# A change to a kernel

A Trainium2 kernel in raw Bass. Each change is traced through the code before it is run; then its result is given, and at the end why.

## The inputs

From the reference program:

~~~python
kernel_name = 'mk_audio_tower_d2_tok_audfeat1024_r4_10583d'
~~~

The reference program's inputs, by name, type and shape:

~~~text
x: float32 [64, 64, 256]
L0_tok_W1: float32 [1024, 256]
L0_tok_b1: float32 [256]
L0_tok_W2: float32 [256, 256]
L0_tok_b2: float32 [256]
L0_attn_w_q: float32 [256, 256]
L0_attn_w_k: float32 [256, 256]
L0_attn_w_v: float32 [256, 256]
L0_attn_w_o: float32 [256, 256]
L0_ffn_w_gate: float32 [256, 8]
L0_ffn_w_expert: float32 [256, 256]
L0_ffn_b_expert: float32 [256]
L1_attn_phazor_real: float32 [256]
L1_attn_phazor_imag: float32 [256]
L1_attn_phazor_init_real: float32 [256]
L1_attn_phazor_init_imag: float32 [256]
L1_attn_last_conv_real: float32 [256]
L1_attn_last_conv_imag: float32 [256]
L1_ffn_Wg: float32 [256, 8]
L1_ffn_W1: float32 [8, 256, 512]
L1_ffn_W2: float32 [8, 256, 512]
L1_ffn_W3: float32 [8, 512, 256]
~~~

## The kernel

This version passes the check below. Parts that the changes do not touch are left out, as marked.

~~~python
from contextlib import ExitStack
import concourse.bass as bass
from concourse import mybir
F32 = mybir.dt.float32
BF16 = mybir.dt.bfloat16
I32 = mybir.dt.int32
ALU = mybir.AluOpType
ACT = mybir.ActivationFunctionType
AX = mybir.AxisListType.X
def audio_tower_kernel(
    nc, x, W1, b1, W2, b2, w_q, w_k, w_v, w_o, w_gate, w_expert, b_expert,
    ph_re, ph_im, pi_re, pi_im, lc_re, lc_im, Wg, M1, M2, M3, out,
):
    P = 128
    B, V, T_IN = x.shape
    DM = W1.shape[1]
    CH = DM // P
    STRIDE = 8
    L = T_IN // STRIDE
    NTOK = B * L
    TILES = NTOK // P
    TS = 4
    STEPS = TILES // TS
    SB = B // STEPS
    SN = TS * P
    BT = P // L
    NH = 16
    HD = DM // NH
    DBLK = DM // 32
    VW = HD + 1
# ... lines 31 to 38 left out
    EARLY = 2 * TS
    FIRST = TILES - TS
    FULL_EARLY, FULL = ((2 * n * P - E * (P - 1) + P - 1) // P for n in (EARLY, FIRST))
# ... lines 42 to 46 left out
    assert L == 32 and BT == TS and HD == 16 and STEPS == 4 and SLOTS % 2 == 1 and FULL % 2 == 1
    xs = nc.dram_tensor("mixture_rows_in", [NTOK, DM], F32, kind="Internal").ap()
# ... lines 49 to 52 left out
    with ExitStack() as ctx:
# ... lines 54 to 90 left out
        H = sb("H", [P, TILES, DM])
# ... lines 92 to 97 left out
        qtok = sb("qtok", [P, TS, DM])
        ktok = sb("ktok", [P, 2, TS * DM])
        head_mask = sb("head_mask", [P, 2])
        head_sum = sb("head_sum", [P, P // HD])
        vtok = sb("vtok", [P, TS, NH, VW])
        QT = sb("QT", [P, TS, DBLK, 32])
        KT = sb("KT", [P, TS, DBLK, 64])
        Eb = sb("Eb", [P, 2, NH, 32])
        PT = sb("PT", [P, 2, NH, 32])
        O = [sb(f"O{u}", [P, TS, DM]) for u in range(2)]
# ... lines 108 to 111 left out
        VX_W = BT * TS * NH * VW
# ... lines 113 to 118 left out
        Vx = part(M1s, 0, BT * TS * NH * VW).rearrange("p (b t h n) -> p b t h n", b=BT, t=TS, h=NH)
# ... lines 120 to 122 left out
        uR = [part(ktok, u * CH * SN, CH * SN) for u in range(2)]
        uI = part(qtok, 0, CH * SN)
# ... lines 125 to 127 left out
        bias_part = part(O[0], 0, 2 * DM).bitcast(BF16).rearrange("p (a b d) -> p a b d", a=2, b=2)
# ... lines 129 to 151 left out
        N3_of = [N3[:]] * (STEPS - 2) + [part(m, 0, TS * DM).rearrange("p (t d) -> p t d", t=TS) for m in (QT, Eb)]
        sil = part(QT, 0, 2 * HID).rearrange("p (u n) -> p u n", u=2)
        yrow = part(O[0], 0, 4 * DM).rearrange("p (u d) -> p u d", u=4)
# ... lines 155 to 159 left out
        SB1, SD, SE = stats("in"), stats("att"), stats("ssm")
        SR = SB1
        mx = sb("mx", [P, 2, NH])
        nm1 = sb("nm1", [P, TS])
        rec = sb("rec", [P, TS, NH])
# ... lines 165 to 190 left out
        psum = ctx.enter_context(nc.psum_tensor("psum", [P, 8, 512], F32))
        bank = [psum[:, i, :] for i in range(8)]
# ... lines 193 to 204 left out
        g_const, g_pow, g_input_im, g_turned, v_state_re, v_state_im = (
            sem(n) for n in "g_const g_pow g_input_im g_turned v_state_re v_state_im".split())
        g_decay = sem("g_decay")
        v_tile, v_dst, v_ssm_added = (sem(n) for n in "v_tile v_dst v_ssm_added".split())
        v_chain, v_ask, v_batch_in, v_xq_rows, v_batch_att, v_oq_rows = (
            sem(n) for n in "v_chain v_ask v_batch_in v_xq_rows v_batch_att v_oq_rows".split())
        v_att_added, v_norm2, v_scales, v_qk, v_less_max, v_probsT = (
            sem(n) for n in "v_att_added v_norm2 v_scales v_qk v_less_max v_probsT".split())
        v_att_rows, v_abs_sum, v_ternary, v_ssm_out, v_mask = (
            sem(n) for n in "v_att_rows v_abs_sum v_ternary v_ssm_out v_mask".split())
# ... lines 215 to 221 left out
        p_abs_sum, p_ternaryT, p_layer1, p_layer2, p_batch_in, p_xqT = (
            sem(n) for n in "p_abs_sum p_ternaryT p_layer1 p_layer2 p_batch_in p_xqT".split())
        p_qkv, p_scores, p_values, p_batch_att, p_oqT, p_proj = (
            sem(n) for n in "p_qkv p_scores p_values p_batch_att p_oqT p_proj".split())
        p_norm2T, p_expert, p_places, p_places2, p_norm3T, p_ssm_rows = (
            sem(n) for n in "p_norm2T p_expert p_places p_places2 p_norm3T p_ssm_rows".split())
# ... lines 228 to 231 left out
        a_norm3, a_norm4, a_ternaryT, a_pad, a_hidden, a_xqT = (
            sem(n) for n in "a_norm3 a_norm4 a_ternaryT a_pad a_hidden a_xqT".split())
        a_qkv, a_exp, a_oqT, a_norm2T, a_norm3T, a_norm4T = (
            sem(n) for n in "a_qkv a_exp a_oqT a_norm2T a_norm3T a_norm4T".split())
        a_pair_gate, a_gate, a_decay, a_slotT, a_silu, a_actT = (
            sem(n) for n in "a_pair_gate a_gate a_decay a_slotT a_silu a_actT".split())
        a_slot_out, a_embed, a_expert, a_k_masked, a_part = (
            sem(n) for n in "a_slot_out a_embed a_expert a_k_masked a_part".split())
# ... lines 240 to 242 left out
        def wait(eng, s, n):
            if n > 0:
                eng.wait_ge(s, n)
        def done(slot, lag):
            return max(0, min(STEPS, slot - lag + 1))
        def together_of(i):
            return i - (D_LAG - B_LAG) + 1
        NORM2_ACT = 2
        def step_of(slot, lag):
            i = slot - lag
            return i if 0 <= i < STEPS else None
        LAGS = range(6)
        A_LAG, B_LAG, C_LAG, D_LAG, N_LAG, S_LAG = LAGS
        SLOTS_OF_STEPS = STEPS + C_LAG
        @block.sync
        def _(sp):
# ... lines 259 to 282 left out
            sp.wait_ge(g_const, 20)
            sp.dma_start(acc[NTOK:NTOK + P, :], zeros).then_inc(d_zero, 16)
            for i in range(STEPS):
                sp.wait_ge(a_qkv, TS * (i + 1))
                if i > 0:
                    sp.wait_ge(p_values, BT * i)
                for b in range(BT):
# ... lines 290 to 299 left out
            sp.wait_ge(p_values, BT * STEPS)
            sp.wait_ge(p_layer2, TS * STEPS)
            sp.dma_start(M1s[:], M1.rearrange("e (c p) h -> p e c h", p=P)).then_inc(d_moe, 16)
            for i in range(STEPS):
# ... lines 304 to 306 left out
                sp.dma_start(acc_tiles[:, TS * i:TS * (i + 1), :], H[:, TS * i:TS * (i + 1), :]).then_inc(d_acc[i], 16)
# ... lines 308 to 313 left out
        def _(pool):
            gp = nc.gpsimd
            gp.iota(row_no[:], pattern=[[1, P]], base=0, channel_multiplier=0,
                    allow_small_or_imprecise_dtypes=True).then_inc(g_const, 1)
            for t, v in ((ident_b, 0.0), (ident, 0.0), (tri_b, 1.0), (batch_mean, 1.0 / L), (ones_e, 1.0),
                         (ones, 1.0), (ones_b, 1.0), (mhalf, -0.5), (mask2, 0.0), (zeros, 0.0)):
                gp.memset(t if t is zeros else t[:], v).then_inc(g_const, 1)
            gp.iota(rank_w[:], pattern=[[-1, E]], base=E, channel_multiplier=0,
                    allow_small_or_imprecise_dtypes=True).then_inc(g_const, 1)
            gp.iota(slot_no[:], pattern=[[1, SLOTS]], base=0, channel_multiplier=0,
                    allow_small_or_imprecise_dtypes=True).then_inc(g_const, 1)
            pool.wait_ge(g_const, 13)
            for t in (ident_b, ident):
                gp.affine_select(out=t[:], in_=t[:], compare_op=ALU.not_equal, fill=1.0, base=0,
                                 pattern=[[-1, P]], channel_multiplier=1).then_inc(g_const, 1)
            gp.affine_select(out=tri_b[:], in_=tri_b[:], compare_op=ALU.is_ge, fill=0.0, base=0,
                             pattern=[[1, P]], channel_multiplier=-1).then_inc(g_const, 1)
            bm = batch_mean[:].rearrange("p (a b) -> p a b", b=L)
            gp.affine_select(out=bm, in_=bm, compare_op=ALU.is_ge, fill=0.0, base=0,
                             pattern=[[-L, BT], [0, L]], channel_multiplier=1).then_inc(g_const, 1)
            pool.wait_ge(g_const, 17)
            gp.affine_select(out=bm, in_=bm, compare_op=ALU.is_ge, fill=0.0, base=L - 1,
                             pattern=[[L, BT], [0, L]], channel_multiplier=-1).then_inc(g_const, 1)
            gp.memset(vtok[:], 1.0).then_inc(g_const, 1)
            gp.memset(Vx, 0.0).then_inc(g_const, 1)
            gp.iota(row_p[:], pattern=[[0, 1]], base=0, channel_multiplier=1,
                    allow_small_or_imprecise_dtypes=True).then_inc(g_const, 1)
            gp.iota(tile_no[:], pattern=[[0, 2], [1, TILES]], base=1, channel_multiplier=0,
                    allow_small_or_imprecise_dtypes=True).then_inc(g_const, 1)
            gp.iota(unread[:], pattern=[[-NTOK, 2]], base=NTOK + P, channel_multiplier=1,
                    allow_small_or_imprecise_dtypes=True).then_inc(g_const, 1)
            gp.iota(expert_no[:], pattern=[[1, E]], base=0, channel_multiplier=0,
                    allow_small_or_imprecise_dtypes=True).then_inc(g_const, 1)
# ... lines 347 to 354 left out
            def table(a):
                return a.rearrange("p c (a l) -> p c a l", a=1).to_broadcast([P, CH, SB, L])
# ... lines 357 to 367 left out
            for slot in range(SLOTS_OF_STEPS):
                iA, iB, iC, iD, iN, iS = (step_of(slot, lag) for lag in LAGS)
                if iA == 0:
# ... lines 371 to 377 left out
                if iB is not None:
                    power(SB1["rstd"][:], SB1["ve"][:])
                if iD is not None:
                    power(SD["rsb"][:], SD["bve"][:])
                if iB is not None:
                    power(SB1["rsb"][:], SB1["bve"][:])
                if iS is not None:
                    pool.wait_ge(v_qk, STEPS)
                    input_im(iS)
                if iN is not None:
                    wait(pool, a_norm3, TS * iN)
# ... lines 389 to 410 left out
            def fetch(j):
# ... lines 412 to 422 left out
                rows = xs[0:(EARLY if j < FULL_EARLY else FIRST) * P, :] if j < FULL else xs
                gp.indirect_dma_start(xrow[:, j % 2, :], None, rows,
# ... lines 425 to 466 left out
        def _(act):
            a = nc.scalar
            def pad(i):
                act.wait_ge((d_x0, d_x1)[i % 2], 32 * (i // 2 + 1))
                a.activation(xin[64:128, i % 2, :, T_IN - STRIDE:T_IN],
                             xin[64:128, i % 2, :, T_IN - STRIDE - 1:T_IN - STRIDE].to_broadcast([64, SB, STRIDE]),
# ... lines 473 to 492 left out
            def exps(i, batches):
                for b in batches:
                    act.wait_ge(v_less_max, BT * i + b + 1)
                    a.activation(Eb[:, b % 2], Eb[:, b % 2], ACT.Exp).then_inc(a_exp, 1)
            def gate_exp(i):
                act.wait_ge(v_gate_in, i + 1)
                a.activation(r0[:, 3], r0[:, 2], ACT.Exp).then_inc(a_gate, 1)
            def norm(S, i, rows, ready, signal):
                act.wait_ge(ready, i + 1)
                for t in range(TS):
                    a.activation(rows[:, t, :], H[:, TS * i + t, :], ACT.Identity, bias=S["am"][:, t:t + 1],
                                 scale=S["rstd"][:, t:t + 1]).then_inc(signal, 1)
            def att_columns(i):
                act.wait_ge(p_oqT, i + 1)
                wait(act, p_proj, TS * i)
                a.activation(oqT[:].rearrange("p c n -> p (c n)"), bank[3].bitcast(BF16), ACT.Copy).then_inc(a_oqT, 1)
            def att_quant(i):
                act.wait_ge(v_att_scale, i + 1)
                for t in range(TS):
                    r = a.activation(O[i % 2][:, t, :], O[i % 2][:, t, :], ACT.Copy, bias=MAGIC,
                                     scale=SD["s"][:, t:t + 1])
                r.then_inc(a_att_quant, 1)
            def norm2_rows(i):
                act.wait_ge(v_norm2, i + 1)
                for t in range(TS):
                    a.activation(O[i % 2][:, t, :], H[:, TS * i + t, :], ACT.Identity, bias=SD["am"][:, t:t + 1],
                                 scale=SD["rstd"][:, t:t + 1]).then_inc(a_norm2, 1)
            def norm2_columns(i):
                act.wait_ge(p_norm2T, i + 1)
# ... lines 522 to 524 left out
                for t in range(TS):
                    act.wait_ge(p_expert, TS * i + t + 1)
                    a.activation(EO[:, t, :], bank[6 + t % 2][:, 0:DE], ACT.Copy).then_inc(a_expert, 1)
            for slot in range(SLOTS_OF_STEPS):
                iA, iB, iC, iD, iN, iS = (step_of(slot, lag) for lag in LAGS)
                together = iB is not None and iD is not None
                def hidden(c):
                    act.wait_ge(p_layer1, CH * iA + c + 1)
                    wait(act, p_layer2, TS * iA)
                    a.activation(h1T[:, c, :], bank[6 + c], ACT.Relu, bias=b1c[:, c:c + 1]).then_inc(a_hidden, 1)
# ... lines 535 to 546 stand in the diff
                    wait(act, p_expert, TS * done(slot - 1, D_LAG))
                    wait(act, v_xq_rows, iB)
                    for t in range(TS):
                        r = a.activation(x1[:, t, :], H[:, TS * iB + t, :], ACT.Identity, bias=nm1[:, t:t + 1],
                                         scale=SB1["rstd"][:, t:t + 1])
                    r.then_inc(a_norm1, 1)
# ... lines 553 to 559 stand in the diff
                    for t in range(TS):
                        r = a.activation(x1[:, t, :], x1[:, t, :], ACT.Copy, bias=MAGIC, scale=SB1["s"][:, t:t + 1])
                    r.then_inc(a_in_quant, 1)
                def embed(i):
                    for k in range(2):
                        act.wait_ge(p_layer2, TS * i + 2 * (k + 1))
                        r = a.activation(H[:, TS * i + 2 * k:TS * i + 2 * k + 2, :].rearrange("p t d -> p (t d)"),
                                         bank[6 + k], ACT.Copy)
                    r.then_inc(a_embed, 1)
                if iA == 0:
                    embed(0)
                    for c in range(CH):
                        act.wait_ge(p_ternaryT, c + 1)
                        a.activation(WT[:, c].rearrange("p w d -> p (w d)"), bank[4 + c].bitcast(BF16), ACT.Copy
                                     ).then_inc(a_ternaryT, 1)
                if iD is not None:
                    att_columns(iD)
                if iB is not None:
                    act.wait_ge(p_xqT, iB + 1)
                    wait(act, p_qkv, TS * iB)
                    a.activation(xqT[:].rearrange("p c n -> p (c n)"), bank[4].bitcast(BF16), ACT.Copy).then_inc(a_xqT, 1)
                if iA is not None and iA > 0:
# ... lines 582 to 587 stand in the diff
                    wait(act, d_vp, 16 * BT * TS * iB)
                    if iB == 0:
                        act.wait_ge(g_const, 19)
                    for t in range(TS):
                        act.wait_ge(p_qkv, TS * iB + t + 1)
                        qk = bank[(3, 5)[t % 2]]
                        a.activation(qtok[:, t, :], qk[:, 0:DM], ACT.Copy, scale=SB1["sw"][:, 0, t:t + 1])
                        a.activation(ktok[:, 0, DM * t:DM * (t + 1)], qk[:, DM:2 * DM], ACT.Copy,
                                     scale=SB1["sw"][:, 1, t:t + 1])
# ... lines 597 to 603 stand in the diff
                if iN is not None:
                    wait(act, p_norm3T, iN)
                    norm(SE, iN, N3, v_norm3_in, a_norm3)
                    act.wait_ge(p_norm3T, iN + 1)
                    wait(act, v_state_re, iN)
                    wait(act, g_input_im, iN)
                    a.activation(xT3, banks(0), ACT.Copy).then_inc(a_norm3T, 1)
                if iD is not None:
                    wait(act, v_xq_rows, done(slot, B_LAG))
                    if iD >= NORM2_ACT:
# ... lines 614 to 619 left out
                if iB is not None:
                    act.wait_ge(v_qk, iB + 1)
                    kT = ktok[:, 1, :].rearrange("p (t n k) -> p t n k", t=TS, n=DBLK)
                    for h in range(2):
                        r = a.activation(KT[:, :, :, 32 * h:32 * (h + 1)], kT, ACT.Copy, scale=head_mask[:, h:h + 1])
                    r.then_inc(a_k_masked, 1)
# ... lines 626 to 635 left out
            gate_exp(2)
            act.wait_ge(v_probsT, BT * STEPS)
            norm(SR, 0, X4[0], v_norm4_in, a_norm4)
            act.wait_ge(d_vp, 16 * BT * TS * STEPS)
            norm4_columns(0)
            att_quant(STEPS - 1)
            act.wait_ge(p_values, BT * STEPS)
# ... lines 643 to 645 left out
            act.wait_ge(p_scores, BT * STEPS)
# ... lines 647 to 656 left out
            gate_exp(3)
# ... lines 658 to 728 left out
        def _(dve):
            v = nc.vector
            chain = [0]
            def ln(ins):
                chain[0] += 1
                ins.then_inc(v_chain, 1)
            def own():
                dve.wait_ge(v_chain, chain[0])
# ... lines 737 to 751 left out
            dve.wait_ge(g_const, 17)
            ln(v.tensor_reduce(head_sum[:], ident[:].rearrange("p (b d) -> p b d", d=HD), AX, ALU.add))
# ... lines 754 to 788 left out
            ln(v.reciprocal(t[11], t[9]))
# ... lines 790 to 802 left out
            ln(v.reciprocal(wmi[:], wm[:]))
# ... lines 804 to 812 left out
            def ssm_tables():
# ... lines 814 to 820 left out
                while n < L:
                    cn = CT[:, :, n:n + 1].to_broadcast([P, CH, n])
                    sn = ST[:, :, n:n + 1].to_broadcast([P, CH, n])
# ... lines 824 to 834 left out
                bc = lambda k: one(vec[:, k, :]).to_broadcast([P, CH, L])
# ... lines 836 to 855 left out
            def norm_stats(S, rows):
                for t_ in range(TS):
                    ln(v.bn_stats(S["st"][:, t_, :], rows(t_)))
                own()
                for t_ in range(TS):
                    ln(v.bn_aggr(S["mv"][:, t_, :], S["st"][:, t_, :]))
                own()
            def ask_rstd(S):
                ask(v.tensor_scalar(S["ve"][:], S["mv"][:, :, 1], EPS, None, ALU.add))
# ... lines 865 to 867 left out
            def scales(S, rows, weights, later=0):
                ln(v.tensor_reduce(S["am"][:], rows, AX, ALU.max, apply_absolute_value=True))
# ... lines 870 to 875 left out
                ln(v.reciprocal(S["s"][:], S["sa"][:]))
# ... lines 877 to 881 left out
            def minus_max(i, b):
                m = mx[:, b % 2, :]
                s_ = bank[b % 2].rearrange("p (h k) -> p h k", k=32)
                dve.wait_ge(p_scores, BT * i + b + 1)
                ln(v.tensor_reduce(m, s_, AX, ALU.max))
                own()
                wait(dve, v_probsT, BT * i + b - 1)
                v.tensor_tensor(Eb[:, b % 2], s_, m.rearrange("p (h a) -> p h a", a=1).to_broadcast([P, NH, 32]),
                                ALU.subtract).then_inc(v_less_max, 1)
            def turn(i, b):
                dve.wait_ge(a_exp, BT * i + b + 1)
                wait(dve, p_values, BT * i + b - 1)
                v.transpose(PT[:, b % 2].rearrange("p h k -> p (h k)"), Eb[:, b % 2].rearrange("p h k -> p (h k)")
                            ).then_inc(v_probsT, 1)
            te = lambda a_: a_.rearrange("p (t a) -> p t a", a=1).to_broadcast([P, a_.shape[-1], E])
            rw = lambda n_: rank_w[:].rearrange("p (a e) -> p a e", a=1).to_broadcast([P, n_, E])
# ... lines 898 to 910 left out
            tab = lambda a_: a_.rearrange("p c (a l) -> p c a l", a=1).to_broadcast([P, CH, SB, L])
            def top_expert(i):
                dve.wait_ge(a_expert, TS * (i + 1))
                lg0 = EO[:, :, DM:DE]
                best(lg0, rg[:, 0, :], rg[:, 1, :], mask_b[:, TS * i:TS * (i + 1), :], r0[:, 0], r0[:, 1])
                v.tensor_tensor(r0[:, 2], lg0, te(rg[:, 0, :]), ALU.subtract).then_inc(v_gate_in, 1)
            def expert_gate(i, z):
# ... lines 918 to 926 left out
                ln(v.reciprocal(rg[:, 4, :], rg[:, 3, :]))
# ... lines 928 to 930 left out
            def expert_sum(i):
                for t_ in range(TS):
                    n = TS * i + t_
                    r = v.scalar_tensor_tensor(H[:, n, :], EO[:, t_, 0:DM], rg[:, 5, t_:t_ + 1], H[:, n, :],
# ... lines 935 to 937 left out
                norm_stats(SE, lambda t_: H[:, TS * i + t_, :])
                ask_rstd(SE)
# ... lines 940 to 974 left out
            def ssm_added(i, S, rows):
                dve.wait_ge(p_ssm_rows, i + 1)
                hh = H[:, TS * i:TS * (i + 1), :].rearrange("p t d -> p (t d)")
                w = TS * DM // len(rows)
                for n_, r_ in enumerate(rows):
# ... lines 980 to 982 left out
                v.engine_nop().then_inc(v_ssm_added, 1)
                norm_stats(S, lambda t_: H[:, TS * i + t_, :])
                ask_rstd(S)
            def att_stats(i):
                norm_stats(SD, lambda t_: O[i % 2][:, t_, :])
                mean, var = SD["mv"][:, :, 0], SD["mv"][:, :, 1]
                ln(v.tensor_copy(SD["bs"][:, 0, :], mean))
                ln(v.tensor_tensor(SD["st"][:, :, 0], mean, mean, ALU.mult))
                own()
                v.tensor_tensor(SD["bs"][:, 1, :], SD["st"][:, :, 0], var, ALU.add).then_inc(v_batch_att, 1)
            def att_center(i):
# ... lines 994 to 1002 left out
                for t_ in range(TS):
                    ln(v.tensor_scalar(O[i % 2][:, t_, :], O[i % 2][:, t_, :], mu[:, t_:t_ + 1], None, ALU.subtract))
            def att_quant(i):
                dve.wait_ge(a_att_quant, i + 1)
                wait(dve, p_oqT, i)
                v.tensor_scalar(oq[:], O[i % 2][:], MAGIC, 127.0, ALU.subtract, ALU.min).then_inc(v_oq_rows, 1)
            def att_added(i):
                for t_ in range(TS):
                    dve.wait_ge(p_proj, TS * i + 2 * (t_ // 2) + 2)
                    hrow = H[:, TS * i + t_, :]
                    ln(v.scalar_tensor_tensor(hrow, bank[6 + t_ // 2][:, DM * (t_ % 2):DM * (t_ % 2 + 1)],
                                              SD["sw"][:, 0, t_:t_ + 1], hrow, ALU.mult, ALU.add))
                own()
                v.engine_nop().then_inc(v_att_added, 1)
                norm_stats(SD, lambda t_: H[:, TS * i + t_, :])
                ask_rstd(SD)
            def att_norm2(i):
                answered()
                if i >= NORM2_ACT:
                    minus_mean(SD, v_norm2)
                    return
                for t_ in range(TS):
# ... lines 1025 to 1049 stand in the diff
                    att_center(iD)
                    if iB is not None:
                        batch_var(later=1)
                        v.scalar_tensor_tensor(nm1[:], SB1["mv"][:, :, 0], -1.0, SB1["rstd"][:], ALU.mult, ALU.mult
                                               ).then_inc(v_norm1_in, 1)
                    own()
                    scales(SD, Oi[:], [(3, 1.0)])
# ... lines 1057 to 1062 stand in the diff
                if iD is not None and not together:
                    att_quant(iD)
                if iB is not None:
                    if not together:
                        mean, r_ = SB1["mv"][:, :, 0], SB1["rstd"]
                        for t_ in range(TS):
                            ln(v.tensor_scalar(x1[:, t_, :], H[:, TS * iB + t_, :], mean[:, t_:t_ + 1],
                                               r_[:, t_:t_ + 1], ALU.subtract, ALU.mult))
                    dve.wait_ge(p_batch_in, iB + 1)
                    ask(v.tensor_scalar(SB1["bve"][:], bank[2][:, 0:TS], EPS, None, ALU.add))
                    wait(dve, a_qkv, TS * iB)
                    if together:
                        dve.wait_ge(a_norm1, together_of(iB))
                    own()
                    scales(SB1, x1[:], [(0, HD ** -0.5), (1, 1.0), (2, 1.0)])
                    if not together:
                        for t_ in range(TS):
                            ln(v.tensor_scalar(x1[:, t_, :], x1[:, t_, :], SB1["s"][:, t_:t_ + 1], MAGIC,
                                               ALU.mult, ALU.add))
                        own()
                    v.engine_nop().then_inc(v_scales, 1)
                if together:
                    att_quant(iD)
                    dve.wait_ge(a_in_quant, together_of(iB))
                if iB is not None:
                    wait(dve, p_xqT, iB)
                    v.tensor_scalar(xq[:], x1[:], MAGIC, 127.0, ALU.subtract, ALU.min).then_inc(v_xq_rows, 1)
                if iN is not None:
                    expert_added(iN, bank[6])
                if iS is not None:
                    if iS == 0:
                        dve.wait_ge(a_k_masked, STEPS)
                        dve.wait_ge(g_decay, 1 + CH)
                    state_re(iS)
                if iC is not None:
                    turn(iC, 0)
                    turn(iC, 1)
                    minus_max(iC, 2)
                    minus_max(iC, 3)
                if iA is not None and iA + 1 < STEPS:
                    sort_x(iA + 1)
                if iB == 0:
                    ssm_tables()
                if iN is not None:
                    answered()
                    minus_mean(SE, v_norm3_in)
                if iD is not None:
                    att_added(iD)
                if iS is not None:
                    state_im(iS)
                if iC is not None:
                    turn(iC, 2)
# ... lines 1115 to 1146 stand in the diff
            count, F, F_end, F_off, F_at, F_lim = (tb[:, n, :] for n in range(6))
            blocks, used, rest, R_end, R_off, R_at, R_lim, left, W_lim, last_at, F_new, F_skip = (
                tb[:, n, :] for n in range(6, 18))
            def top_two(lo, n, z):
                ts = slice(lo, lo + n)
                here = lg[:, ts, :]
                ln(v.tensor_copy(here, z[:, 0:n * E].rearrange("p (t e) -> p t e", e=E)))
                own()
                best(here, rs[:, 0, ts], rs[:, 1, ts], ra[:, 0, ts], ra[:, 2, ts], ra[:, 3, ts])
# ... lines 1156 to 1248 left out
            def pair_slots(n):
                ln(v.tensor_tensor(ra[:, 5:7, 0:n], ra[:, 0:2, 0:n], ra[:, 4:5, 0:n].to_broadcast([P, 2, n, E]), ALU.mult))
# ... lines 1251 to 1259 left out
            def slots_hot(which, tiles, n, s):
                v.tensor_tensor(in_slot[which], kt(s[:, :, 0:tiles], n),
                                slot_no[:, 0:n].rearrange("p (k t s) -> p k t s", k=1, t=1).to_broadcast([P, 2, tiles, n]),
# ... lines 1263 to 1271 left out
            def rows_hot(i):
                v.tensor_tensor(in_row[i], kt(row_of[:, :, TS * i:TS * (i + 1)], P),
                                row_no[:].rearrange("p (k t s) -> p k t s", k=1, t=1).to_broadcast([P, 2, TS, P]),
                                ALU.is_equal).then_inc(v_row, 1)
            def experts_of(which, lo, n, ends):
                ln(v.tensor_tensor(cmp[which][:, 0:n], eb(ends, n),
                                   slot_no[:, 0:n].rearrange("p (s a) -> p s a", a=1).to_broadcast([P, n, E]), ALU.is_le))
# ... lines 1279 to 1285 left out
            def rest_experts():
# ... lines 1287 to 1292 left out
                v.engine_nop().then_inc(v_slot_expert, 1)
# ... lines 1294 to 1307 left out
            def gates_of(n, ts):
# ... lines 1309 to 1311 left out
                ln(v.reciprocal(gates[:, 0, ts], rs[:, 7, ts]))
# ... lines 1313 to 1327 left out
                    r = v.tensor_tensor(gate_table[which][:, :, :, m, :], in_slot[which],
                                        kt(gate_part[:, m, :, 0:tiles], n), ALU.mult)
                r.then_inc(v_gate_table, 1)
            def slot_gates(which, lo, n, z):
                dve.wait_ge(p_gate_table, which + 1)
                g = gate_slot[:, lo:lo + n]
                ln(v.tensor_copy(g, z[:, 0:n]))
                own()
                ln(v.tensor_tensor(g, g, z[:, n:2 * n], ALU.add))
# ... lines 1337 to 1343 stand in the diff
            state_turn(1)
            answered()
            minus_mean(SR, v_norm4_in)
            att_center(last)
            ssm_added(1, SR, [banks(4)])
            own()
            scales(SD, O[last % 2][:], [(3, 1.0)], later=1)
            v.engine_nop().then_inc(v_att_scale, 1)
            answered()
# ... lines 1353 to 1377 left out
            top_expert(3)
# ... lines 1379 to 1386 left out
            for j in range(FULL):
# ... lines 1388 to 1401 left out
                if j == 4:
# ... lines 1403 to 1405 left out
                    v.engine_nop().then_inc(v_ranked, 1)
# ... lines 1407 to 1457 left out
            with dve.Fori(0, REST // 2) as t_:
                slot_gate(2 * t_ + FULL, 1)
                slot_gate(2 * t_ + FULL + 1, 0)
        @block.tensor
        def _(pe):
            mm = nc.tensor.matmul
            tr = nc.tensor.transpose
            def layer1(i, c, lo=0, hi=STRIDE):
                if c == 0 and lo == 0:
                    if i == 0:
                        pe.wait_ge(d_w1, 32)
                    wait(pe, v_sorted, i)
                    wait(pe, a_embed, i)
                order = list(range(RH, STRIDE)) + list(range(RH))
                for n, r in list(enumerate(order))[lo:hi]:
                    if i == 0 and c == 0:
                        if r < RH:
                            pe.wait_ge(a_plane, r + 1)
                        else:
                            pe.wait_ge(v_plane, r - RH + 1)
                    elif r == 0 and c == 0:
                        pe.wait_ge(a_sorted, i)
                    last = mm(bank[6 + c], W1s[:, r, P * c:P * (c + 1)],
                              xr[:, i % 2, r].rearrange("p b l -> p (b l)"),
                              start=(n == 0), stop=(n == STRIDE - 1))
                if hi == STRIDE:
                    last.then_inc(p_layer1, 1)
            def layer2(i):
                pe.wait_ge(a_hidden, CH * (i + 1))
                if i == 0:
                    pe.wait_ge(d_w2, 16)
                    pe.wait_ge(v_biases, 1)
                for t in range(TS):
                    z = bank[6 + t // 2][:, DM * (t % 2):DM * (t % 2 + 1)]
                    for c in range(CH):
                        mm(z, h1T[:, c, P * t:P * (t + 1)], W2s[:, c, :], start=(c == 0), stop=False)
                    mm(z, ones_b[:], bias3[:, 0, :], start=False, stop=True).then_inc(p_layer2, 1)
            def scores(i, slot, batches):
                pe.wait_ge(a_k_masked, i + 1)
                wait(pe, a_norm2T, done(slot - 1, D_LAG))
                wait(pe, a_norm3T, done(slot - 1, N_LAG))
                for b in batches:
                    wait(pe, v_less_max, BT * i + b - 1)
                    for n in range(DBLK):
                        for t in range(TS):
                            last = mm(bank[b % 2][32 * t:32 * t + 32, 64 * n:64 * n + 64],
                                      QT[32 * b:32 * b + 32, t, n, :], KT[32 * b:32 * b + 32, t, n, :],
                                      start=True, stop=True)
# ... lines 1506 to 1512 stand in the diff
                    for b in batches:
                        last = mm(bank[2 + h // 4][32 * b:32 * b + 32, w * (h % 4):w * (h % 4 + 1)],
                                  PT[:, b % 2, h, :], Vx[:, b, :, h, :], start=True, stop=True)
                last.then_inc(p_values, len(batches))
            def state_rows(i, z):
                pe.wait_ge(v_ssm_out, i + 1)
                for t in range(TS):
                    for c in range(CH):
                        last = tr(z[t // 2][:, DM * (t % 2) + P * c:DM * (t % 2) + P * (c + 1)],
# ... lines 1522 to 1542 left out
            def places0(i, to):
                pe.wait_ge(v_gate_in, i + 1)
                mk = mask_b[:]
                z = to[:, 0:TS * E].rearrange("p (t e) -> p t e", e=E)
                here = TS * i
                mm(z, tri_b[:], mk[:, here:here + TS, :], start=True, stop=False)
                for n in range(here):
                    mm(z, ones_b[:], mk[:, n:n + 1, :].to_broadcast([P, TS, E]), start=False, stop=False)
                for t in range(TS - 1):
                    last = mm(z[:, t + 1:TS, :], ones_b[:], mk[:, here + t:here + t + 1, :].to_broadcast([P, TS - 1 - t, E]),
                              start=False, stop=(t == TS - 2))
                last.then_inc(p_places, 1)
            def att_mean(i):
                pe.wait_ge(v_batch_att, i + 1)
                mm(bank[3][:, 0:2 * TS], batch_mean[:], SD["bs"][:].rearrange("p a t -> p (a t)"),
                   start=True, stop=True).then_inc(p_batch_att, 1)
# ... lines 1559 to 1565 left out
            def att_proj(i):
                pe.wait_ge(a_oqT, i + 1)
# ... lines 1568 to 1572 left out
            def norm2_columns(i):
                pe.wait_ge(v_norm2, i + 1)
                wait(pe, a_norm2, TS * (i + 1 - NORM2_ACT))
                for c in range(CH):
                    for t in range(TS):
                        last = tr(bank[c][:, P * t:P * (t + 1)], O[i % 2][:, t, P * c:P * (c + 1)], ident[:])
                last.then_inc(p_norm2T, 1)
# ... lines 1580 to 1589 left out
            def batch_mean_in(i, slot):
                pe.wait_ge(v_batch_in, i + 1)
                wait(pe, v_att_rows, done(slot - 1, C_LAG))
                mm(bank[2][:, 0:TS], batch_mean[:], SB1["bs"][:, 0, :], start=True, stop=True).then_inc(p_batch_in, 1)
            def in_columns(i):
                if i == 0:
                    pe.wait_ge(a_ternaryT, CH)
                pe.wait_ge(v_xq_rows, i + 1)
                for c in range(CH):
                    for t in range(TS):
                        last = tr(bank[4].bitcast(BF16)[:, SN * c + P * t:SN * c + P * (t + 1)],
                                  xq[:, t, P * c:P * (c + 1)], ident_b[:])
# ... lines 1602 to 1608 stand in the diff
                    for c in range(CH):
                        mm(bank[(3, 5)[t % 2]], xqT[:, c, P * t:P * (t + 1)],
                           WT[:, c, 0:2, :].rearrange("p w d -> p (w d)"), start=(c == 0), stop=(c == CH - 1))
                    for c in range(CH):
                        last = mm(bank[(2, 4)[t % 2]][:, 0:DM], xqT[:, c, P * t:P * (t + 1)],
                                  WT[:, c, 2, :], start=(c == 0), stop=(c == CH - 1))
                    last.then_inc(p_qkv, 1)
            layer1(0, 0)
            pe.wait_ge(g_const, 19)
            pe.wait_ge(v_abs_sum, 1)
            mm(bank[2][:, 0:4], ones[:], wsum[:], start=True, stop=True).then_inc(p_abs_sum, 1)
            layer1(0, 1)
            layer2(0)
            pe.wait_ge(v_ternary, 1)
            for c in range(CH):
# ... lines 1624 to 1627 left out
                last.then_inc(p_ternaryT, 1)
            layer1(1, 0, 0, 4)
            batch_mean_in(0, 1)
            layer1(1, 0, 4)
            layer1(1, 1, 0, 3)
            in_columns(0)
            layer1(1, 1, 3)
            qkv(0, 1)
            layer2(1)
            layer1(2, 0, 0, 3)
            scores(0, 2, range(0, 2))
            layer1(2, 0, 3, 6)
# ... lines 1640 to 1654 stand in the diff
            layer1(3, 1, 0, 2)
            batch_mean_in(2, 3)
            layer1(3, 1, 2, 5)
            scores(1, 3, range(2, BT))
            layer1(3, 1, 5, 7)
            att_columns(0)
            layer1(3, 1, 7)
# ... lines 1662 to 1686 stand in the diff
                if iD is not None:
                    att_columns(iD)
                if iB is not None:
                    in_columns(iB)
                if iD is not None:
                    wait(pe, a_expert, TS * done(slot - 1, D_LAG))
                    wait(pe, v_kept, done(slot, N_LAG))
                    att_proj(iD)
                if iB is not None:
                    qkv(iB, slot)
                if iC is not None:
                    values(iC, slot, range(0, 2))
                if iN is not None:
                    wait(pe, v_less_max, BT * done(slot, C_LAG))
                    wait(pe, a_norm2T, done(slot - 1, D_LAG))
                    norm3_columns(iN, bank[0:2])
                if iC is not None:
                    values(iC, slot, range(2, BT))
                if iD is not None:
                    wait(pe, v_less_max, BT * done(slot, C_LAG))
                    wait(pe, a_norm3T, done(slot, N_LAG))
                    norm2_columns(iD)
                    expert_rows(iD)
            def places2(n, lo, hi, counted, z):
# ... lines 1711 to 1714 left out
                for t in range(lo + w - 1):
                    here = max(t + 1, lo)
                    last = mm(zt[:, here - lo:w, :], ones_b[:], mask2[:, t:t + 1, :].to_broadcast([P, lo + w - here, E]),
# ... lines 1718 to 1738 left out
            pe.wait_ge(v_att_rows, STEPS)
            state_rows(0, bank[4:6])
            att_mean(last)
            pe.wait_ge(a_expert, TS * last)
            places0(2, bank[6])
# ... lines 1744 to 1812 left out
            def behind_up(j):
# ... lines 1814 to 1817 left out
                if j == 1:
                    pe.wait_ge(v_ssm_added, 3)
                    places0(3, bank[1])
# ... lines 1821 to 1888 left out
~~~

## The check

Each version is built for the chip and then run in the instruction-level simulator with its race detector on. The run must end, and the outputs must be finite and agree with the reference within bounds. A version can fail by a data race, a semaphore race, a deadlock, NaN or inf, wrong values, a read of memory that it has not written, or a refusal by the build. The simulator fills memory that was never written with NaN and refuses most reads of bytes that still belong to an earlier tile. The race detector takes semaphore waits and drains, with what follows from them, as order. Queue order serves between TensorE's matmuls and transposes, except in the row-tile case below; on another engine it does not order a compute instruction's write after an earlier compute instruction's read, whatever the distance. It also counts as data races, when nothing orders them, two engines on one PSUM bank and 32-partition quadrant, reads included; two matmuls from different row tiles of one tiling mode into one bank and quadrant; and two Pool instructions in which different Q7 cores both read or both write the same 16 partitions, the cores being counted from each operand's start partition. A wait on an engine's compute instruction covers its earlier compute instructions. Most reads of SBUF or PSUM bytes last written under another tensor's name are refused, padding included.

## Change 1, to the kernel above

~~~diff
--- before.py
+++ after.py
@@ -535,12 +535,14 @@
                 if iA is not None:
                     if iA + 1 < STEPS:
                         pad(iA + 1)
+                    if iC is not None and not together:
+                        exps(iC, range(0, 2))
                     hidden(0)
                     if iA == 0:
                         hidden(1)
                     if iA + 1 < STEPS:
                         sort_x(iA + 1)
-                if iN is not None:
+                if iN is not None and not (iN == 0):
                     gate_exp(iN)
                 if together:
                     act.wait_ge(v_norm1_in, together_of(iB))
@@ -553,7 +555,9 @@
                     att_quant(iD)
                 elif iD is not None:
                     att_quant(iD)
-                if iC is not None:
+                if iN is not None and (iN == 0):
+                    gate_exp(iN)
+                if iC is not None and (together or iA is None):
                     exps(iC, range(0, 2))
                 if together:
                     act.wait_ge(v_scales, iB + 1)
@@ -582,6 +586,8 @@
                     hidden(1)
                 if iC is not None and iN is None:
                     exps(iC, range(2, BT))
+                if iA is not None and iC is not None:
+                    embed(iA)
                 if iB is not None:
                     act.wait_ge(v_scales, iB + 1)
                     wait(act, v_qk, iB)
@@ -597,7 +603,7 @@
                         a.activation(vtok[:, t, :, 0:HD],
                                      bank[(2, 4)[t % 2]][:, 0:DM].rearrange("p (h d) -> p h d", d=HD),
                                      ACT.Copy, scale=SB1["sw"][:, 2, t:t + 1]).then_inc(a_qkv, 1)
-                if iA is not None and iA > 0:
+                if iA is not None and iA > 0 and iC is None:
                     embed(iA)
                 if iC is not None and iN is not None:
                     exps(iC, range(2, BT))
@@ -1025,25 +1031,47 @@
                     r = v.tensor_scalar(O[i % 2][:, t_, :], H[:, TS * i + t_, :], SD["mv"][:, t_, 0:1],
                                         SD["rstd"][:, t_:t_ + 1], ALU.subtract, ALU.mult)
                 r.then_inc(v_norm2, 1)
+            def in_stats(i):
+                dve.wait_ge(a_embed, i + 1)
+                norm_stats(SB1, lambda t_: H[:, TS * i + t_, :])
+                ask_rstd(SB1)
+            def qk_turned(i):
+                dve.wait_ge(a_qkv, TS * (i + 1))
+                wait(dve, p_scores, BT * i)
+                wait(dve, a_k_masked, i)
+                if i == 0:
+                    dve.wait_ge(p_ternaryT, CH)
+                v.transpose(QT[:].rearrange("p t n k -> p (t n k)"), qtok[:].rearrange("p t d -> p (t d)"))
+                v.transpose(ktok[:, 1, :], ktok[:, 0, :]).then_inc(v_qk, 1)
+            def att_rows(i):
+                dve.wait_ge(p_values, BT * (i + 1))
+                wait(dve, p_norm2T, i - 1)
+                HB = NH // 4
+                rows = [bank[2 + k][:, 0:HB * TS * VW].rearrange("p (h t n) -> p h t n", h=HB, t=TS)
+                        for k in range(4)]
+                recs = [rec[:, :, HB * k:HB * (k + 1)].rearrange("p t (h a) -> p h t a", a=1) for k in range(4)]
+                for k in range(4):
+                    ln(v.reciprocal(recs[k], rows[k][:, :, :, HD:VW]))
+                own()
+                for k in range(4):
+                    ln(v.tensor_tensor(O[i % 2][:, :, HB * HD * k:HB * HD * (k + 1)].rearrange("p t (h d) -> p h t d", d=HD),
+                                       rows[k][:, :, :, 0:HD], recs[k].to_broadcast([P, HB, TS, HD]), ALU.mult))
+                own()
+                v.engine_nop().then_inc(v_att_rows, 1)
             for slot in range(SLOTS_OF_STEPS):
                 iA, iB, iC, iD, iN, iS = (step_of(slot, lag) for lag in LAGS)
                 if iD is not None:
                     Oi = O[iD % 2]
-                    att_stats(iD)
                 if iB is not None:
-                    i = iB
-                    dve.wait_ge(a_embed, i + 1)
-                    norm_stats(SB1, lambda t_: H[:, TS * i + t_, :])
-                    ask_rstd(SB1)
+                    if iB < 2:
+                        in_stats(iB)
                     def batch_var(later=0):
                         answered(later)
                         ln(v.tensor_tensor(SB1["bs"][:, 1, :], SB1["mv"][:, :, 1], SB1["rstd"][:], ALU.mult))
                         own()
                         v.tensor_tensor(SB1["bs"][:, 0, :], SB1["bs"][:, 1, :], SB1["rstd"][:], ALU.mult
                                         ).then_inc(v_batch_in, 1)
-                if iN is not None:
-                    if iN == 0:
-                        dve.wait_ge(g_const, 24)
+                if iN is not None and not (iN == 0):
                     top_expert(iN)
                 together = iB is not None and iD is not None
                 if iD is not None:
@@ -1057,6 +1085,9 @@
                     v.engine_nop().then_inc(v_att_scale, 1)
                 elif iB is not None:
                     batch_var()
+                if iN is not None and (iN == 0):
+                    dve.wait_ge(g_const, 24)
+                    top_expert(iN)
                 if iC is not None:
                     minus_max(iC, 0)
                     minus_max(iC, 1)
@@ -1115,32 +1146,19 @@
                     turn(iC, 3)
                 if iD is not None:
                     att_norm2(iD)
+                values_first = iA is not None and iC is not None
+                if values_first:
+                    att_rows(iC)
+                    att_stats(iC)
+                    in_stats(iB + 1)
                 if iB is not None:
-                    dve.wait_ge(a_qkv, TS * (iB + 1))
-                    wait(dve, p_scores, BT * iB)
-                    wait(dve, a_k_masked, iB)
-                    if iB == 0:
-                        dve.wait_ge(p_ternaryT, CH)
-                    v.transpose(QT[:].rearrange("p t n k -> p (t n k)"), qtok[:].rearrange("p t d -> p (t d)"))
-                    v.transpose(ktok[:, 1, :], ktok[:, 0, :]).then_inc(v_qk, 1)
+                    qk_turned(iB)
                 if iC == STEPS - 1:
                     state_turn(0)
                     state_re(1)
-                if iC is not None:
-                    dve.wait_ge(p_values, BT * (iC + 1))
-                    wait(dve, p_norm2T, iC - 1)
-                    HB = NH // 4
-                    rows = [bank[2 + k][:, 0:HB * TS * VW].rearrange("p (h t n) -> p h t n", h=HB, t=TS)
-                            for k in range(4)]
-                    recs = [rec[:, :, HB * k:HB * (k + 1)].rearrange("p t (h a) -> p h t a", a=1) for k in range(4)]
-                    for k in range(4):
-                        ln(v.reciprocal(recs[k], rows[k][:, :, :, HD:VW]))
-                    own()
-                    for k in range(4):
-                        ln(v.tensor_tensor(O[iC % 2][:, :, HB * HD * k:HB * HD * (k + 1)].rearrange("p t (h d) -> p h t d", d=HD),
-                                           rows[k][:, :, :, 0:HD], recs[k].to_broadcast([P, HB, TS, HD]), ALU.mult))
-                    own()
-                    v.engine_nop().then_inc(v_att_rows, 1)
+                if iC is not None and not values_first:
+                    att_rows(iC)
+                    att_stats(iC)
             eb = lambda a_, n_: a_.rearrange("p (a e) -> p a e", a=1).to_broadcast([P, n_, E])
             kt = lambda a_, n_: a_.rearrange("p k (t a) -> p k t a", a=1).to_broadcast([P, 2, a_.shape[2], n_])
             place, slot_in, row_of = (slot_of[:, n] for n in range(3))
@@ -1337,7 +1355,6 @@
                 own()
                 v.tensor_tensor(g, g, z[:, 2 * n:3 * n], ALU.add).then_inc(v_gate_slot, 1)
             last = STEPS - 1
-            att_stats(last)
             state_im(1)
             ssm_added(0, SR, [banks(4)])
             top_expert(2)
@@ -1506,7 +1523,12 @@
                     last.then_inc(p_scores, 1)
             def values(i, slot, batches):
                 pe.wait_ge(d_vp, 16 * BT * TS * (i + 1))
-                wait(pe, a_qkv, TS * done(slot, B_LAG))
+                if slot < STEPS:
+                    pe.wait_ge(a_xqT, slot)
+                    pe.wait_ge(v_xq_rows, slot)
+                    wait(pe, a_oqT, done(slot, D_LAG))
+                else:
+                    wait(pe, a_qkv, TS * done(slot, B_LAG))
                 pe.wait_ge(v_probsT, BT * i + batches[-1] + 1)
                 for h in range(NH):
                     w = TS * VW
@@ -1602,7 +1624,10 @@
                 last.then_inc(p_xqT, 1)
             def qkv(i, slot):
                 pe.wait_ge(a_xqT, i + 1)
-                wait(pe, a_oqT, done(slot, D_LAG))
+                if slot < STEPS:
+                    wait(pe, v_att_rows, done(slot, C_LAG))
+                else:
+                    wait(pe, a_oqT, done(slot, D_LAG))
                 pe.wait_ge(v_xq_rows, i + 1)
                 for t in range(TS):
                     wait(pe, a_qkv, TS * i + t - 1)
@@ -1640,15 +1665,16 @@
             batch_mean_in(1, 2)
             layer1(2, 0, 6)
             scores(0, 2, range(2, BT))
-            layer1(2, 1, 0, 4)
+            layer1(2, 1, 0, 2)
             in_columns(1)
-            layer1(2, 1, 4)
+            layer1(2, 1, 2)
+            values(0, 2, range(0, 2))
+            layer2(2)
+            values(0, 2, range(2, BT))
             qkv(1, 2)
-            layer2(2)
-            values(0, 2, range(0, 2))
-            values(0, 2, range(2, BT))
             layer1(3, 0, 0, 5)
             pe.wait_ge(v_att_rows, 1)
+            pe.wait_ge(a_qkv, TS * 2)
             att_mean(0)
             layer1(3, 0, 5)
             scores(1, 3, range(0, 2))
@@ -1662,25 +1688,29 @@
             in_columns(2)
             pe.wait_ge(a_hidden, CH * STEPS)
             att_proj(0)
-            qkv(2, 3)
+            values(1, 3, range(0, 2))
             pe.wait_ge(v_att_added, 1)
             layer2(3)
-            values(1, 3, range(0, 2))
             values(1, 3, range(2, BT))
+            qkv(2, 3)
             wait(pe, v_less_max, BT * done(3, C_LAG))
             norm2_columns(0)
+            pe.wait_ge(a_qkv, TS * 3)
+            att_mean(1)
             pe.wait_ge(d_we, 48)
             pe.wait_ge(a_embed, STEPS)
             expert_rows(0)
             for slot in range(STEPS, SLOTS_OF_STEPS):
                 iA, iB, iC, iD, iN, iS = (step_of(slot, lag) for lag in LAGS)
-                if iD is not None:
+                if iD is not None and iD > 1:
                     pe.wait_ge(v_att_rows, done(slot - 1, C_LAG))
                     att_mean(iD)
-                if iN is not None:
+                if iN is not None and not (iN == 0):
                     places0(iN, bank[6])
                 if iB is not None:
                     batch_mean_in(iB, slot)
+                if iN is not None and (iN == 0):
+                    places0(iN, bank[6])
                 if iC is not None:
                     scores(iC, slot, range(0, 2))
                     scores(iC, slot, range(2, BT))
~~~

### Trace

1. The hunks, in order.
 - ACT slot loop: `exps(iC, range(0, 2))` moves before `hidden(0)` in the slot with iA and iC but not `together`. `gate_exp(0)` moves after `att_quant`.
 - ACT: `embed(iA)` moves ahead of the q/k/v evacuation when iC exists (PSUM banks 6, 7, H, `a_embed`).
 - DVE: bodies become `in_stats`, `qk_turned` and `att_rows`. `att_stats` runs right after `att_rows`; `in_stats(iB + 1)` runs early; `att_rows` precedes `qk_turned` in slots 2 and 3 (SB1, SD, O, banks 2 to 5).
 - DVE: `top_expert(0)` moves after `v_att_scale`; the tail `att_stats(last)` goes.
 - PE: `values` waits on `a_xqT`, `v_xq_rows`, `a_oqT` for slot < 4; `qkv` waits on `v_att_rows` there.
 - PE: values before qkv in slots 2 and 3, `att_mean(1)` moved up, `places0(0)` after `batch_mean_in`.

2. Slot table, from lags 0 to 5 and STEPS 4: slot 1 is A1 B0; slot 2 is A2 B1 C0; slot 3 is A3 B2 C1 D0; slot 4 is B3 C2 D1 N0; slot 5 is C3 D2 N1 S0. `together` holds in slots 3 and 4. `values_first` holds in slots 2 and 3.
 - exps(0..1): slot 2 uses the new place; slot 3 (`together`) and slots 4, 5 (`iA is None`) use the old one. One call each.
 - embed: slot 1 by `iC is None`, slots 2 and 3 by the new line, slot 0 by `embed(0)`. One each.
 - in_stats: 0 and 1 by `iB < 2`; 2 and 3 from slots 2 and 3. att_stats: 0, 1 through `values_first`, 2, 3 through the last branch. Four each.

3. Can slot 2 deadlock? ACT now blocks on `v_less_max` 1 and 2 before `hidden(0)`. DVE reaches `minus_max(0,0)` after `in_stats(1)` (`a_embed` 2, set in slot 1) and `batch_var()`. PE issues `layer1(2,0,0,3)`, then `scores(0, 2, range(0, 2))`, needing only `a_k_masked` 1. Neither needs hidden(0) of step 2, so ACT proceeds.
 PE next: `batch_mean_in(1,2)`, rest of layer1, scores 2..3 (`v_less_max` 1, 2), `in_columns(1)` (`v_xq_rows` 2), values(0..1): `a_xqT` 2, `v_probsT` 2. DVE `turn(0,0)`, `turn(0,1)` need `a_exp` 2, already issued. Then `layer2(2)` needs `a_hidden` 6; ACT's hidden(1) needs `p_layer1` 6, issued before values. Values(2..3) need `v_probsT` 4: turn 2 needs `p_values` 1 (the first call gives 2) and `a_exp` 3, which ACT gives before `embed(2)`. `qkv(1,2)` needs `v_att_rows` 1, from `p_values` 4. ACT's embed waits `p_layer2` 10 and 12, ahead of qkv on PE. DVE `in_stats(2)` waits `a_embed` 3, then `qk_turned(1)` waits `a_qkv` 8. No cycle.

4. Can slot 3 deadlock? PE: `att_mean(0)` (`v_batch_att` 1, `a_qkv` 8), scores(1), `batch_mean_in(2,3)`, `att_columns(0)`, `in_columns(2)`, `a_hidden` 8, `att_proj(0)`, values(0..1), then `v_att_added` 1. DVE has `turn(1,0)` and `turn(1,1)` before `att_added(0)`, giving `v_probsT` 6. `turn(1,2)` comes after `att_added` and needs `p_values` 5; PE has reached 6. It also needs `a_exp` 7, issued by ACT after hidden(1) and before `embed(3)`. Layer2(3) needs only `v_att_added` and hidden. Then values reach `p_values` 8, `att_rows(1)` gives `v_att_rows` 2, `qkv(2,3)` runs, and `qk_turned(2)` gets `a_qkv` 12. `norm2_columns(0)` needs `v_norm2` 1, issued before `att_rows(1)`. `att_mean(1)` needs `v_batch_att` 2, issued before `in_stats(3)`. Closed.

5. PSUM banks 2 to 5: may values overwrite live data now that `a_qkv` is not waited for?
 - Bank 4 holds `in_columns`; `pe.wait_ge(a_xqT, slot)` with 2 and 3 is exactly iB + 1, so the ACT read is over.
 - Bank 2 holds `batch_mean_in`; DVE reads it in `ask(... bank[2][:, 0:TS] ...)` before `v_xq_rows` iB + 1, which is waited for.
 - Bank 3 in slot 3 holds `att_columns(0)`; `a_oqT` done(3,3) = 1 covers it. Slot 2 has no such use.
 - Banks 3 and 5 from the previous qkv: `a_xqT` 2 comes after all of slot 1's ACT reads; in slot 3 PE already waited for `a_qkv` 8.
 Then qkv overwrites banks 2 to 5 after `v_att_rows` 1 or 2, whose nop follows `own()` over all row reads. The dropped `a_oqT` wait is held by values.

6. `att_mean` writes bank 3. For 0: `v_att_rows` 1 and `a_qkv` 8. For 1: `a_qkv` 12, and `v_batch_att` 2 follows att_rows(1). Does anything write bank 3 before DVE's `att_center` uses it? For 0, the next writer is `att_columns(0)`, behind DVE's quantised rows. For 1, `expert_rows(0)` (banks 6, 7) comes next, then slot 4 has `batch_mean_in` (bank 2), `places0` (bank 6), scores (0, 1), then `att_columns(1)`. Closed, with the body of `att_center` left out.
 `batch_mean_in(3,4)` reuses bank 2 after qkv(2): PE has waited for `a_qkv` 12.

7. Does `att_stats(1)` at the end of slot 3 overwrite SD of step 0 while it is read? `att_norm2(0)` reads `SD["mv"]` and `SD["rstd"]` in tensor_scalars that are not in the v_chain. Queue order alone would not order the later `bn_aggr` write. `att_rows(1)` and `norm_stats` lie between with `own()`; that wait on a later DVE instruction covers the earlier reads. ACT's `norm2_rows` reads `am` and `rstd`, and `att_quant` reads `s`; `att_stats` writes only st, mv and bs. PE's read of `SD["bs"]` for step 0 precedes bank 3's result, on which the whole D chain depends. `att_stats(3)` at the end of slot 5 follows `minus_mean` and another `own()`.

8. Does `in_stats(iB + 1)` damage SB1? It rewrites st, mv, ve, and Pool rewrites rstd. In slot 2 the readers are DVE ops, the last of them in the chain and followed by `own()`, and Pool's power on ve, behind `answered()`. In slot 3 ACT reads rstd and nm1 for x1; DVE has `wait_ge(a_norm1, together_of(iB))` before `scales`, so the new ask, and Pool's write behind it, is ordered. `SB1["sw"]`, still read by ACT during qkv, is written only in `scales`, behind `wait(dve, a_qkv, TS * iB)`.
 Ask order against Pool's printed order: in slot 3 the early ask follows `att_norm2`'s `answered()`, and in slots 2 and 3 no other ask lies between the early one and the next slot's first. Pool's next power for iB is SB1 rstd. `batch_var(later=1)` still follows att_center's ask. The sequence is unchanged.

9. O: `att_rows(1)` writes O[1] while `norm2_columns(0)` reads O[0]. `att_rows(2)` writes O[0] behind `p_norm2T` 1. QT, ktok: `qk_turned` keeps `p_scores` and `a_k_masked`; ACT keeps `v_qk`. Vx: Sync waits for `p_values` 4i before refilling, values wait for `d_vp`; values(0) no longer needing `a_qkv` 8 removes no order on Vx.

10. Slot 4's gate. DVE: `v_att_scale` 2, `top_expert(0)`, `minus_max(2,0)`. ACT: `att_quant(1)`, `gate_exp(0)`, exps: the same order. PE: `batch_mean_in(3,4)` needs `v_batch_in` 4, given before `top_expert`; `places0` then needs `v_gate_in` 1, which follows `a_expert` 4 and so covers ACT's reads of bank 6. The `g_const` 24 wait travels with `top_expert(0)`. Slot 5 keeps the old order, and `att_mean(2)` finds `v_batch_att` 3 from slot 4.

11. Build matters: the removed `i = iB` has no printed later user in the loop; the helpers take `i` as parameter. No new tensor or operand form appears.

12. No fault found. The riskiest new access is values writing banks 2 to 5 ahead of qkv, closed by `pe.wait_ge(a_xqT, slot)`, `pe.wait_ge(v_xq_rows, slot)` and the `v_att_rows` wait in `qkv`. The remaining risk is in left-out bodies such as `power` and `att_center`. The forecast is a pass.

Verdict before the run: it passes the check (chance of passing: 86 in 100).

### Result

The version passed the check. It also gave the right result on a Trainium2 chip.

## Why change 1 passed

A near version failed with a data race:

~~~text
PsumBankConflict: PSUM bank conflict (core 0): PE WRITE(psum) and the earlier Activation READ(psum) both use PSUM bank 3, partitions 0-31, and nothing orders them: the earlier instruction is Activation instruction #62 and engine PE is only synchronized with Activation instructions through #60.
Prior Instruction I-759 : ACT Activation out=[dt.float32@ktok_set+512:[[2048, 128], [1, 256]]] in=[dt.float32@psum_set+1792:[[4096, 128], [1, 256]], 0, dt.float32@sw_in_set+6:[[16, 128], [1, 1]], 0] func=ActivationFunctionType.Copy 
[cut]
~~~

From that version to this one:

~~~diff
--- before.py
+++ after.py
@@ -1675,4 +1675,5 @@
             layer1(3, 0, 0, 5)
             pe.wait_ge(v_att_rows, 1)
+            pe.wait_ge(a_qkv, TS * 2)
             att_mean(0)
             layer1(3, 0, 5)
~~~

The tightest place is PSUM bank 3 between `qkv(1, 2)` and `att_mean(0)`. The change puts both `values(0, ...)` calls before `qkv(1, 2)`, so `pe.wait_ge(v_att_rows, 1)` no longer says anything about that qkv: DVE gives `v_att_rows` 1 in `att_rows(0)`, and `qkv` itself waits for it before writing.

`qkv` uses `bank[(3, 5)[t % 2]]`, so t = 0 and t = 2 fill bank 3. Inside it `wait(pe, a_qkv, TS * i + t - 1)` reaches 4 + 3 - 1 = 6 at t = 3, which covers ACT's reads for t = 0 and 1 only. `att_mean` then writes `bank[3][:, 0:2 * TS]`. The added `pe.wait_ge(a_qkv, TS * 2)` asks for 8, so ACT's t = 2 reads are over.

Without that line the near version met "PE WRITE(psum) and the earlier Activation READ(psum)" on bank 3. Its ACT instruction writes `ktok_set+512`, which is `DM * t` with width 256 at t = 2, and its scale is at `sw_in_set+6`, t = 2 of the second row of four. PE was synchronised through #60, the read is #62. That the writer is `att_mean(0)` is likely; the printed message does not name it. The rule, one PSUM bank and quadrant for one engine at a time, is in the Trainium skill's PSUM page and the message.

The trace in hindsight. Step 6 decided it: "For 0: `v_att_rows` 1 and `a_qkv` 8" names the wait that the near version lacked. Step 12 ranked the values writes as riskiest, while the failure recorded for the near version lay at `att_mean(0)`.

Step 5 holds where it says "`a_xqT` 2 comes after all of slot 1's ACT reads": in ACT's order the `a_xqT` activation of slot 2 does follow those reads, and their completion is covered because a wait on an engine's compute instruction covers its earlier compute instructions. Steps 6, 8 and 12 rest partly on left-out bodies, `att_center` and `power`. The pass settles those doubts for the simulator; the right result on the chip is a separate run.

To carry over. When a change reorders two users of a PSUM bank, recheck each later writer of that bank: a wait that once followed the other engine's last read may now precede it.
